# A change to a kernel

A Trainium2 kernel in raw Bass. Each change is traced through the code before it is run; then its result is given, and at the end why.

## The kernel

This version passes the check below. Parts that the changes do not touch are left out, as marked.

~~~python
import itertools
import math
from contextlib import ExitStack
import concourse.bass as bass
from concourse import mybir
F32 = mybir.dt.float32
BF16 = mybir.dt.bfloat16
F16 = mybir.dt.float16
I32 = mybir.dt.int32
ALU = mybir.AluOpType
ACT = mybir.ActivationFunctionType
AX = mybir.AxisListType
# ... lines 13 to 15 left out
WIN = 64
M = IMG * WIN
TILES = M // P
HD = 8
NH = D // HD
# ... lines 21 to 26 left out
GCH = 8
# ... lines 28 to 43 left out
def reach(j):
    share = 16384 / P / TILES
    first, last = GCH * j, GCH * j + GCH
    low = (last + 4.3 * math.sqrt(last)) / share
# ... lines 48 to 55 left out
NSRC = GH * GE + GH
# ... lines 57 to 59 left out
def twice(eng, n, body):
    body(0, 0, True)
    body(1, 1, True)
    with eng.Fori(1, n // 2) as i:
# ... lines 64 to 109 left out
def allocate_constants(mem, a, k):
# ... lines 111 to 114 left out
    k.relbias = mem.sb("relbias", [P, NH, WIN])
# ... lines 116 to 175 left out
def tokenize(nc, mem, a, k, h, xT_all, edges, lists, loads):
# ... lines 177 to 196 left out
    with nc.Block() as block:
        @block.sync
        def _(sp):
# ... lines 200 to 208 left out
            with nc.allow_non_contiguous_dma(reason="bias columns"):
# ... lines 210 to 213 left out
        def _(pool):
# ... lines 215 to 225 left out
            pool.affine_select(k.headmask[:], k.headmask[:], [[-D, 2], [-HD, NH]], ALU.is_ge, 0.0,
# ... lines 227 to 234 left out
            pool.affine_select(k.headmask[:], k.headmask[:], [[D, 2], [HD, NH]], ALU.is_ge, 0.0,
                               base=HD - 1, channel_multiplier=-1).then_inc(masked, 1)
# ... lines 237 to 273 left out
        def _(act):
            for c in range(n):
# ... lines 276 to 278 left out
                act.activation(xT[c % 2][0:D, :].rearrange("k (s j) -> k s j", j=8),
                               pT[c % 2][:].rearrange("k j s -> k s j"), ACT.Copy).then_inc(copied, 1)
            act.wait_ge(bias_turned, 1)
            act.activation(k.relbias[:], bias_ps[:], ACT.Copy)
# ... lines 283 to 313 left out
def normalize(nc, mem, k, h, xn, xT, call, projections, weight=None, out=None, affine=None,
              beside=None, halves=None, offset=None):
    s, xc, sq, xs, pT, pj = k.ln_s, xn, k.big, k.ln_xs, k.ln_pT, k.ln_pj
    step, centered, squared, summed, rooted, inverted, scaled, turned, evacuated, mapped, saved = k.ln_sems
# ... lines 318 to 320 left out
    with nc.Block() as block:
# ... lines 322 to 352 left out
                if g > 1:
                    invert(g - 2)
            if N:
                for c in range(n):
                    save(c)
                    if beside:
                        beside(dve, c)
        @block.gpsimd
        def _(pool):
            for c in range(n):
                pool.wait_ge(inverted, groups + c // 2 + 1)
                if c > 1:
                    pool.wait_ge(turned, chunks + c - 1)
                part = slice(4 * c, 4 * c + 4)
                pool.tensor_tensor(xs[c % 2][:], xc[:, part, :], bc(s[:, 4, part], D), ALU.mult)\
                    .then_inc(scaled, 1)
        @block.scalar
        def _(act):
            def evacuate(c):
                act.wait_ge(turned, chunks + c + 1)
                x = xT[0:D, c * 512:(c + 1) * 512] if halves is None else halves[:, c * 256:(c + 1) * 256]
                if affine is None:
                    ins = act.activation(x, pT[c % 2][:], ACT.Copy)
                else:
                    ins = act.activation(x, pT[c % 2][:], ACT.Identity, bias=affine[:, 1:2], scale=affine[:, 0:1])
                ins.then_inc(evacuated, 1)
            for g in range(G + 3):
                if g < G:
                    part = slice(8 * g, 8 * g + 8)
                    act.wait_ge(centered, groups + g + 1)
                    act.activation(sq[:, part, :], xc[:, part, :], ACT.Square).then_inc(squared, 1)
                if 0 < g <= G:
                    part = slice(8 * g - 8, 8 * g)
                    act.wait_ge(summed, groups + g)
                    act.activation(s[:, 3, part], s[:, 2, part], ACT.Sqrt, bias=k.eps[:, 0:1], scale=1.0 / D)\
                       .then_inc(rooted, 1)
                if g > 2:
                    evacuate(2 * g - 6)
                    evacuate(2 * g - 5)
        @block.tensor
        def _(pe):
            def project(c):
                pe.wait_ge(evacuated, chunks + c + 1)
                if c > 1:
                    pe.wait_ge(saved, projected + c - 1)
                for t in range(4):
                    if halves is None:
                        tile = slice((4 * c + t) * P, (4 * c + t + 1) * P)
                        ins = pe.matmul(pj[c % 2][:, t, 0:N], xT[:, tile], weight)
                    else:
                        half, x = slice(t % 2 * D, (t % 2 + 1) * D), t // 2
                        ins = pe.matmul(pj[c % 2][:, t % 2, x * N:(x + 1) * N],
                                        halves[half, (2 * c + x) * P:(2 * c + x + 1) * P], weight[half])
                ins.then_inc(mapped, 1)
            for c in range(n):
                pe.wait_ge(scaled, chunks + c + 1)
                if c > 1:
                    pe.wait_ge(evacuated, chunks + c - 1)
                for t in range(4 if halves is None else 2):
                    rows = xs[c % 2][:, t, :] if halves is None else \
                        xs[c % 2][:, 2 * t:2 * t + 2, :].rearrange("p t d -> p (t d)")
                    ins = pe.transpose(pT[c % 2][:, t * P:(t + 1) * P], rows, k.ident[:])
                ins.then_inc(turned, 1)
                if N and c > 0:
                    project(c - 1)
            if N:
                project(n - 1)
def window_attention(nc, mem, k, xT, h, edges, lists):
    qk = [mem.sb(f"wa_qk{b}", [P, 2, WIN]) for b in range(2)]
    kbd = [mem.sb(f"wa_kbd{b}", [P, NH, WIN]) for b in range(2)]
    vbd = [mem.sb(f"wa_vbd{b}", [P, 2, NH // 2, 2, HD + 1]) for b in range(2)]
    sc = [mem.sb(f"wa_scores{b}", [P, NH, WIN]) for b in range(2)]
    pr = [mem.sb(f"wa_probs{b}", [P, NH, WIN]) for b in range(2)]
    prT = [mem.sb(f"wa_probsT{b}", [P, NH // 2, P]) for b in range(2)]
    mx = [mem.sb(f"wa_max{b}", [P, NH]) for b in range(2)]
    rs = [mem.sb(f"wa_rsum{b}", [P, NH]) for b in range(2)]
    o = [mem.sb(f"wa_o{b}", [P, D]) for b in range(2)]
    oT = [mem.sb(f"wa_oT{b}", [D + 1, P]) for b in range(2)]
    qkv_ps = [mem.ps("wa_qkv_ps", [P, 512])] * 2
    edges.stage(mem)
# ... lines 433 to 446 stand in the diff
            edges.store_lo(sp)
        @block.gpsimd
        def _(pool):
            def keys(c, b, first):
                pool.wait_ge(qk_ready, c + 1)
                if not first:
                    pool.wait_ge(scores_done, c - 1)
                pool.tensor_tensor(kbd[b][:], bc_at(qk[b][:, 1, :], 1, NH),
                                   bc(k.headmask[:, 0, :], WIN), ALU.mult).then_inc(kbd_ready, 1)
# ... lines 456 to 465 stand in the diff
            shift(n - 1, 1)
        @block.tensor
        def _(pe):
            def qkv(c, b, first):
                if c:
                    pe.wait_ge(qk_ready, c)
                    pe.wait_ge(vbd_ready, c)
                pe.sem_inc(k.pe_passed, 1)
                for r in range(2):
                    half = xT[:, c * P + r * WIN:c * P + (r + 1) * WIN]
                    for j in range(2):
                        pe.matmul(qkv_ps[b][r * D:(r + 1) * D, j * WIN:(j + 1) * WIN],
                                  k.wqkv[:, j * D:(j + 1) * D], half)
                for r in range(2):
                    window = xT[:, c * P + r * WIN:c * P + (r + 1) * WIN]
                    for t in range(2):
                        out = qkv_ps[b][t * WIN:(t + 1) * WIN, 2 * D + r * (D // 2):2 * D + (r + 1) * (D // 2)]
                        ins = pe.matmul(out.rearrange("s (g d) -> s g d", d=HD), window,
                                        k.wqkv[:, 2 * D:3 * D].rearrange("k (g t d) -> k t g d", t=2, d=HD)[:, t])
                ins.then_inc(qkv_done, 1)
            def scores(c, b, first):
# ... lines 487 to 493 stand in the diff
                    ins = pe.matmul(s_ps[b][half], qk[b][half, 0, :], kbd[b][half])
                ins.then_inc(scores_done, 1)
            def turn(c, b, first):
                pe.wait_ge(exp_done, c + 1)
                if not first:
                    pe.wait_ge(probsT_ready, c - 1)
                for g in range(NH // 2):
                    ins = pe.transpose(t_ps[b][:, g, :], pr[b][:, 2 * g:2 * g + 2, :], k.ident[:])
                ins.then_inc(probs_turned, 1)
            def values(c, b, first):
                pe.wait_ge(probsT_ready, c + 1)
                pe.wait_ge(vbd_ready, c + 1)
                if not first:
                    pe.wait_ge(added, c - 1)
                for r in range(2):
                    for g in range(NH // 2):
                        ins = pe.matmul(o_ps[b][r * WIN:(r + 1) * WIN, OW * g:OW * (g + 1)],
                                        prT[b][:, g, r * WIN:(r + 1) * WIN], vbd[b][:, r, g])
                ins.then_inc(o_done, 1)
            def turn_out(c, b):
                pe.wait_ge(o_scaled, c + 1)
                pe.sem_inc(k.pe_passed, 1)
                pe.transpose(o_ps[b][0:D, 128:256], o[b][:], k.ident[:]).then_inc(o_turned, 1)
            def project(c, b):
                pe.wait_ge(oT_ready, c + 1)
                pe.matmul(o_ps[b][:, 256:256 + D], oT[b][:], k.wproj[:]).then_inc(proj_done, 1)
            def step(c, b, first=False, start=False, end=False):
                turn(c, b, first)
                if not end:
                    qkv(c + 2, b, False)
                if not start:
                    turn_out(c - 1, 1 - b)
                values(c, b, first)
                if not start:
                    project(c - 1, 1 - b)
                if not end:
                    scores(c + 2, b, False)
                edges.multiply(pe, c, k)
            pe.wait_ge(ones, 6)
            qkv(0, 0, True)
            qkv(1, 1, True)
            scores(0, 0, True)
            scores(1, 1, True)
            step(0, 0, first=True, start=True)
            step(1, 1, first=True)
            for c in range(2, n - 2):
                step(c, c % 2)
            step(n - 2, 0, end=True)
            step(n - 1, 1, end=True)
            turn_out(n - 1, 1)
            project(n - 1, 1)
        @block.scalar
        def _(act):
            act.wait_ge(zeroed, 2)
            def queries(c, b, first):
                act.wait_ge(qkv_done, c + 1)
                if not first:
                    act.wait_ge(scores_done, c - 1)
                act.activation(qk[b][:].rearrange("d j s -> d (j s)"), qkv_ps[b][:, 0:2 * WIN],
                               ACT.Copy).then_inc(qk_ready, 1)
            def values(c, b, first):
                if not first:
                    act.wait_ge(o_done, c - 1)
                v = qkv_ps[b][:, 2 * D:3 * D].rearrange("s (r g d) -> s r g d", r=2, d=HD)
                for t in range(2):
                    half = slice(t * WIN, (t + 1) * WIN)
                    act.activation(vbd[b][half, :, :, t, 0:HD], v[half], ACT.Copy)\
                       .then_inc((v0_ready, vbd_ready)[t], 1)
            def probs(c, b, first):
                act.wait_ge(shifted, c + 1)
                if not first:
                    act.wait_ge(probs_turned, c - 1)
                act.activation(pr[b][:], sc[b][:], ACT.Exp).then_inc(exp_done, 1)
            def turned(c, b, first):
                act.wait_ge(probs_turned, c + 1)
                if not first:
                    act.wait_ge(o_done, c - 1)
                act.activation(prT[b][:], t_ps[b][:], ACT.Copy).then_inc(probsT_ready, 1)
# ... lines 572 to 578 stand in the diff
                if not start:
                    outT(c - 1, 1 - b)
                if not last:
# ... lines 582 to 594 stand in the diff
            step(n - 1, 1, end=True, last=True)
            outT(n - 1, 1)
# ... lines 597 to 608 stand in the diff
            def scale(c, b, first):
                dve.wait_ge(o_done, c + 1)
                out = o_ps[b][:, 0:NH * (HD + 1)].rearrange("q (h d) -> q h d", d=HD + 1)
                dve.reciprocal(rs[b][:], out[:, :, HD]).then_inc(rsum_done, 1)
                dve.wait_ge(rsum_done, c + 1)
                if not first:
                    dve.wait_ge(o_turned, c - 1)
                dve.tensor_tensor(o[b][:].rearrange("q (h d) -> q h d", d=HD), out[:, :, 0:HD],
                                  bc(rs[b][:], HD), ALU.mult).then_inc(o_scaled, 1)
            def add(c, b):
                dve.wait_ge(proj_done, c + 1)
                dve.tensor_tensor(h[:, bass.ds(c, 1), :].rearrange("p a d -> p (a d)"),
                                  h[:, bass.ds(c, 1), :].rearrange("p a d -> p (a d)"),
                                  o_ps[b][:, 256:256 + D], ALU.add).then_inc(added, 1)
            for b in range(2):
                dve.memset(vbd[b][:], 0.0).then_inc(zeroed, 1)
            dve.wait_ge(zeroed, 2)
            for b in range(2):
                for x in range(2):
                    dve.memset(vbd[b][x * WIN:(x + 1) * WIN, :, :, x, HD:HD + 1], 1.0).then_inc(ones, 1)
                dve.memset(oT[b][D:D + 1, :], 1.0).then_inc(ones, 1)
            for b in range(2):
                bias(b, b, True)
            for c in range(n):
                b = c % 2
                edges.now = c
                for _ in range(3):
                    next(lists, None)
                scale(c, b, c < 2)
                if c > 0:
                    add(c - 1, 1 - b)
                if c + 2 < n:
                    bias(c + 2, b, False)
            add(n - 1, 1)
class EdgeLists:
    def __init__(self, mem, nc):
        self.scratch = mem.sb("edge_scratch", [P, 3 * EC + REST])
        self.src, self.dst = (self.scratch[:, x * EC:x * EC + EC].bitcast(I32) for x in range(2))
        self.room = mem.sb("list_onehots", [P, GCH * P * RING + GCH * RCH * REACH * RING + GCH * RCH * REACH // 2
                                            + 4 * RC], BF16)
        self.keys, self.other = mem.sb("edge_keys", [P, EC]), mem.sb("edge_other", [P, EC])
        self.lasts = self.scratch[:, 2 * EC:3 * EC]
        self.rest = self.scratch[:, 3 * EC:3 * EC + REST]
        self.more, self.eight = mem.sb("edge_more", [P, XC]), mem.sb("edge_eight", [P, 8])
        self.last_found = mem.sb("last_found", [P, LC])
        self.digits = [self.scratch[:, x * LC:x * LC + LC].bitcast(I32) for x in range(2)]
        self.late_digits = [self.room[:].bitcast(F32)[:, 8192 + x * RC:8192 + x * RC + RC].bitcast(I32) for x in range(2)]
        self.last_lo, self.last_hi = mem.sb("last_dst_lo", [P, LC], BF16), mem.sb("last_dst_hi", [P, LC], BF16)
        self.counts, self.before = mem.sb("found_counts", [P, TILES]), mem.sb("found_before", [P, TILES])
        self.low, self.high = mem.sb("reach_low", [P, RC]), mem.sb("reach_high", [P, RC])
        self.lower, self.iota16 = mem.sb("lower_partitions", [P, P]), mem.sb("iota_fp16", [P, P], F16)
        self.iota_rep = mem.sb("iota_fp16_twice", [P, P, 2], F16)
        self.iota_p, self.iota_far = mem.sb("iota_partition", [P, 1]), mem.sb("iota_partition_far", [P, 1])
        self.ones = mem.sb("all_ones", [P, P])
        self.src_index, self.slot_lo = mem.sb("slot_src_index", [P, SC], I32), mem.sb("slot_dst_lo", [P, SC])
        self.near, self.far = (mem.sb(f"slot_{x}_lo", [P, RCHUNKS, SIDE], F16) for x in ("near", "far"))
        self.loT = mem.sb("slot_dst_lo_T", [P, 2, P], BF16)
        self.found = mem.sb("edge_found", [P, RC])
        self.lo_dram = nc.dram_tensor("slot_lo_dram", (SC, P), BF16, kind="Internal").ap()
        self.stat, self.top = mem.sb("edge_stat", [P, 2]), mem.sb("edge_top", [P, 2])
        self.lim = mem.sb("edge_limits", [P, 2], I32)
        self.limits = mem.sb("edge_trips", [P, 2], I32)
        (self.loaded, self.step, self.reduced, self.counted, self.found_more, self.passed, self.filled,
         self.bucketed, self.prefixed, self.move_ready, self.moved, self.decoded, self.turned, self.turned_out,
         self.lo_stored) = (mem.sem("edges_" + x) for x in (
             "loaded", "step", "rest_reduced", "rest_counted", "more_found", "vector_waits_passed", "reach_filled",
             "bucketed", "prefixed", "move_ready", "moved", "decoded", "lo_turned", "lo_turned_out", "lo_stored"))
        self.done = 0
        self.now = -1
    def load(self, sp, edges):
        edges = edges.rearrange("a (p c) -> a p c", p=P)
        sp.dma_start(self.src, edges[0]).then_inc(self.loaded, 16)
        sp.dma_start(self.dst, edges[1]).then_inc(self.loaded, 16)
    def stage(self, mem):
        self.bank = mem.ps("edge_bank", [P, 512])
        room = self.scratch[:, 2 * LC:2 * LC + 10 * RC]
        self.ints = [room[:, x * RC:(x + 1) * RC].bitcast(I32) for x in range(3)]
        self.floats = [room[:, x * RC:(x + 1) * RC] for x in range(3, 8)]
        self.slot = [room[:, x * RC:(x + 1) * RC].bitcast(I32) for x in range(8, 10)]
        room = self.room[:]
# ... lines 689 to 699 left out
    def constants(self, pool):
        for j in range(FOUND_CHUNKS):
            low, high = reach(j)
            part = slice(GCH * j, GCH * j + GCH)
            pool.memset(self.low[:, part], float(low)).then_inc(self.filled, 1)
            pool.memset(self.high[:, part], float(high)).then_inc(self.filled, 1)
# ... lines 706 to 729 left out
    def form(self, dve, k):
        A, B, L = self.keys[:], self.other[:], self.lasts
        rest = self.rest
        dve.wait_ge(self.loaded, 32)
        self.after(dve, dve.tensor_scalar(A, self.src, float(M - 1), 1.0, ALU.min, ALU.add))
        self.after(dve, dve.scalar_tensor_tensor(B, self.dst, float(M), A, ALU.mult, ALU.add))
        yield
        self.after(dve, dve.scalar_tensor_tensor(B, self.dst, float(M), B, ALU.is_lt, ALU.mult))
        yield
        self.after(dve, dve.scalar_tensor_tensor(L, A, float(M), B, ALU.is_equal, ALU.mult))
# ... lines 740 to 779 left out
        for t in range(TILES):
            x, y = columns(t)
            dve.tensor_scalar(self.match[:, t, 0:y - x], bucket[:, x:y], float(t + 1), 0.0, ALU.is_equal, ALU.add,
# ... lines 783 to 918 left out
    def find_more(self, dve):
# ... lines 920 to 922 left out
        self.after(dve, dve.tensor_scalar(lim[:, 1:2], self.top[:, 0:1], float(GX - 1), None, ALU.add))
# ... lines 924 to 929 left out
        with dve.Fori(0, trips) as i:
# ... lines 931 to 937 left out
def graph_router(nc, mem, a, k, hg, edges, lists, xT, ys, gates):
# ... lines 939 to 942 left out
    last, counts = mem.sb("last_row", [P, NSRC]), mem.sb("last_counts", [P, TILES])
# ... lines 944 to 952 left out
    step = mem.sem("nodes_step")
# ... lines 954 to 1008 left out
    (dst_done, dst_taken, added, leaky, shifted, exp_done, weighted, first_part, part_left, second_part, parts_ready,
     summed, taken, finished) = (mem.sem("edge_" + x) for x in (
         "dst_done", "dst_taken", "added", "leaky", "shifted", "exp_done", "weighted", "first_part", "part_left",
# ... lines 1012 to 1018 left out
    (more_step, more_keyed, more_src, more_dst, more_shifted, more_exp, more_ready, more_used) = (
        mem.sem("more_" + x) for x in ("step", "keyed", "src_gathered", "dst_gathered", "shifted", "exp", "ready",
# ... lines 1021 to 1026 left out
    with nc.Block() as block:
        @block.vector
        def _(dve):
# ... lines 1030 to 1035 left out
            def chunk(c):
# ... lines 1037 to 1047 left out
                dve.tensor_tensor(ee[b][:, 0], ee[b][:, 1], ad[b][:, :, GH:NDST], ALU.subtract).then_inc(shifted, 1)
                dve.wait_ge(exp_done, c + 1)
# ... lines 1050 to 1144 left out
            after(dve.tensor_tensor(e[:, 1], dview, bc_at(last[:, W:NSRC], 1, TILES), ALU.add))
# ... lines 1146 to 1151 left out
            for hh in range(GH):
                after(dve.tensor_tensor(from_last[:, :, hh, 0:GE], bc_at(last[:, hh * GE:(hh + 1) * GE], 1, TILES),
                                        bc(from_last[:, :, hh, GE], GE), ALU.mult))
            dve.wait_ge(iota_ready, 2)
            for c in range(RCHUNKS):
# ... lines 1157 to 1172 left out
                if c == MIDDLE:
                    with dve.Fori(0, trips) as i:
# ... lines 1175 to 1179 left out
        def _(pool):
# ... lines 1181 to 1192 left out
            for c in range(RCHUNKS):
# ... lines 1194 to 1196 left out
                if c == MIDDLE + 1:
# ... lines 1198 to 1200 left out
                    with pool.Fori(0, trips) as i:
# ... lines 1202 to 1211 left out
        def _(sp):
# ... lines 1213 to 1222 left out
            sp.dma_start(last[:], bass.AP(srow_dram.tensor, (M - 1) * NSRC, [[0, P], [1, NSRC]]))\
# ... lines 1224 to 1233 left out
        def _(act):
# ... lines 1235 to 1239 left out
            def save(c):
                act.wait_ge(y_done, c + 1)
                act.activation(ys[c % 2][c // 8][:, c // 2 % 4 * 512:(c // 2 % 4 + 1) * 512], y_ps[c % 2][:],
                               ACT.Identity, bias=k.b2_0[:, c % 2:c % 2 + 1]).then_inc(y_saved, 1)
# ... lines 1244 to 1247 left out
            for c in range(RCHUNKS):
                act.wait_ge(shifted, c + 1)
                act.activation(val[c % 2][:, :, :, GE], ee[c % 2][:, 0], ACT.Exp).then_inc(exp_done, 1)
# ... lines 1251 to 1254 left out
                if c == MIDDLE:
                    act.wait_ge(edges.found_more, 3)
                    trips = act.value_load(edges.limits[0:1, 1:2], min_val=1, max_val=XC // GX)
                    with act.Fori(0, trips) as i:
# ... lines 1259 to 1262 left out
        def _(pe):
# ... lines 1264 to 1276 left out
            def sums(c):
# ... lines 1278 to 1281 left out
                for t, first, last in ((0, 0, NEAR), (1, FAR, RCH)):
                    for j in range(first, last):
                        i = j - first
                        ins = pe.matmul(sum_ps[b][:, t].rearrange("p s v -> p (s v)"), onehot[b][t][:, i // 2, :, i % 2],
                                        parts[b][:, j].rearrange("p s v -> p (s v)"), start=j == first,
                                        stop=j == last - 1)
# ... lines 1288 to 1314 left out
            for c in range(RCHUNKS):
# ... lines 1316 to 1324 left out
                if c == MIDDLE:
                    pe.wait_ge(edges.found_more, 3)
                    trips = pe.value_load(edges.limits[0:1, 1:2], min_val=1, max_val=XC // GX)
                    with pe.Fori(0, trips) as i:
# ... lines 1329 to 1354 left out
    with nc.Block() as block:
# ... lines 1356 to 1390 left out
        def _(act):
# ... lines 1392 to 1394 left out
            act.activation(st[:, 3], st[:, 2], ACT.Sqrt, bias=k.eps[:, 0:1], scale=1.0 / W).then_inc(std_ready, 1)
    top = TopTwo(mem, k.lower0, E0, scores, gates, "moe0")
    with nc.Block() as block:
        @block.vector
        def _(dve):
            top.shift(dve)
# ... lines 1401 to 1405 left out
class TopTwo:
    def __init__(self, mem, lower, E, scores, gates, name):
# ... lines 1408 to 1410 left out
        self.step, self.shifted, self.exp_done = (
            mem.sem(f"{name}_choose_{x}") for x in ("step", "shifted", "exp_done"))
# ... lines 1413 to 1418 left out
    def shift(self, dve):
        self.after(dve, dve.tensor_reduce(self.s[:, 0], self.scores[:], AX.X, ALU.max))
        dve.tensor_tensor(self.z[:], self.scores[:], bc(self.s[:, 0], self.E), ALU.subtract).then_inc(self.shifted, 1)
    def exponentials(self, act):
        act.wait_ge(self.shifted, 1)
        act.activation(self.z[:], self.z[:], ACT.Exp).then_inc(self.exp_done, 1)
    def choose(self, dve, tiles):
# ... lines 1426 to 1438 left out
        dve.wait_ge(self.exp_done, 1)
# ... lines 1440 to 1444 left out
def combine(nc, mem, k, ys, gates, h):
# ... lines 1446 to 1456 left out
    with nc.Block() as block:
# ... lines 1458 to 1490 left out
        def _(act):
            for c in range(n):
# ... lines 1493 to 1495 left out
                act.activation(gT[c % 2][:], g_ps[c % 2][:], ACT.Copy).then_inc(copied, 1)
# ... lines 1497 to 1531 left out
def experts(nc, mem, k, x2, logits, gates, h, out):
# ... lines 1533 to 1554 left out
    with nc.Block() as block:
# ... lines 1556 to 1618 left out
        def _(act):
            def gelu(u):
# ... lines 1621 to 1623 left out
                act.activation(hs[u % 2][:], h_ps[u % 2][:], ACT.Gelu, bias=k.b1_1[:, u % E:u % E + 1])\
                   .then_inc(gelu_done, 1)
            def turned(i):
# ... lines 1627 to 1629 left out
                act.activation(gT[i % 2][:], g_ps, ACT.Copy).then_inc(gT_ready, 1)
            def gate(u):
# ... lines 1632 to 1634 left out
                act.activation(G[u % 2][:], G_ps[:], ACT.Copy).then_inc(G_ready, 1)
            top.exponentials(act)
            act.wait_ge(picked, 3)
            act.activation(pick[:].rearrange("r e t (a m) -> r (e t a) m", a=2),
                           bc(pick_small[:].rearrange("r e t a -> r (e t a)"), D), ACT.Copy).then_inc(pick_ready, 1)
# ... lines 1640 to 1651 left out
        def _(dve):
# ... lines 1653 to 1678 left out
            top.shift(dve)
# ... lines 1680 to 1718 left out
def image_attention(nc, mem, k, xT, yT, stats):
# ... lines 1720 to 1722 left out
    sc = [mem.sb(f"ia_scores{b}", [P, 4, WIN]) for b in range(2)]
# ... lines 1724 to 1730 left out
    s_ps = [mem.ps(f"ia_s_ps{b}", [P, 4, WIN]) for b in range(2)]
    t_ps = [mem.ps(f"ia_t_ps{b}", [WIN, 4, P]) for b in range(2)]
    names = ("x_ready", "qk_done", "v_done", "qk_ready", "v_ready", "scores_done", "max_done", "shifted", "exp_done",
             "sum_done", "rsum_done", "probs_done", "turned", "probsT_ready", "o_done", "oT_ready", "y_done",
             "y_saved", "counted", "ones", "xs_zeroed", "oT_zeroed")
    (x_ready, qk_done, v_done, qk_ready, v_ready, scores_done, max_done, shifted, exp_done, sum_done, rsum_done,
# ... lines 1737 to 1739 left out
    def steps(eng, step):
        step(0, 0, True)
        step(1, 1, True)
        with eng.Fori(1, n // 2 - 1) as i:
# ... lines 1744 to 1749 left out
    with nc.Block() as block:
# ... lines 1751 to 1762 left out
            def step(c, b, first):
                if has(c, 2):
                    take(c + 2, b, False)
                if has(c, 1):
                    normal(c + 1, 1 - b, isinstance(c, int) and c == 0)
# ... lines 1768 to 1775 left out
        def _(pe):
# ... lines 1777 to 1793 left out
            def scores(c, b, first):
                pe.wait_ge(qk_ready, c + 1)
                if not first:
                    pe.wait_ge(shifted, c - 1)
                pe.sem_inc(k.pe_passed, 1)
                for p in range(2):
                    for r in range(2):
                        half = slice(r * D, (r + 1) * D)
                        pe.matmul(s_ps[b][half, p, :], qk[b][half, 0, p, :], qk[b][half, 1, p, :])
            def more_scores(b):
                for p in range(2, 4):
                    for r in range(2):
                        half = slice(r * D, (r + 1) * D)
                        ins = pe.matmul(s_ps[b][half, p, :], qk[b][half, 0, p, :], qk[b][half, 1, p, :])
                ins.then_inc(scores_done, 1)
# ... lines 1809 to 1828 left out
            def step(c, b, first):
                turn(c, b, first)
                if has(c, 1):
                    scores(c + 1, 1 - b, isinstance(c, int) and c == 0)
                values_out(c, b)
                if has(c, 1):
                    more_scores(1 - b)
                project(c, b)
                if has(c, 2):
                    queries(c + 2, b, False)
                    values_in(c + 2, b, False)
# ... lines 1840 to 1848 left out
        def _(act):
            def queries(c, b, first):
                act.wait_ge(qk_done, c + 1)
                if not first:
                    act.wait_ge(scores_done, c - 1)
                act.activation(qk[b][:].rearrange("d j a s -> d (j a s)"), qk_ps[b][:], ACT.Copy)\
                   .then_inc(qk_ready, 1)
            def values_in(c, b, first):
# ... lines 1857 to 1859 left out
                act.activation(v[b][:].rearrange("s w d -> s (w d)"), v_ps[b][:], ACT.Copy).then_inc(v_ready, 1)
            def exps(c, b, first):
                act.wait_ge(shifted, c + 1)
                if not first:
                    act.wait_ge(probs_done, c - 1)
                act.activation(ex[b][:], sc[b][:], ACT.Exp, scale=1.0 / D).then_inc(exp_done, 1)
            def turn(c, b, first):
# ... lines 1867 to 1869 left out
                act.activation(prT[b][:], t_ps[b][:], ACT.Copy).then_inc(probsT_ready, 1)
            def output(c, b, first):
# ... lines 1872 to 1874 left out
                act.activation(oT[b][0:D, :], qk_ps[b][0:D, :], ACT.Copy).then_inc(oT_ready, 1)
            def step(c, b, first):
                turn(c, b, first)
                output(c, b, first)
                if has(c, 1):
                    exps(c + 1, 1 - b, isinstance(c, int) and c == 0)
                if has(c, 2):
                    queries(c + 2, b, False)
                    values_in(c + 2, b, False)
# ... lines 1884 to 1890 left out
        def _(dve):
# ... lines 1892 to 1896 left out
            def shift(c, b, first):
                dve.wait_ge(scores_done, c + 1)
                dve.tensor_reduce(mx[b][:], s_ps[b][:], AX.X, ALU.max).then_inc(max_done, 1)
                dve.wait_ge(max_done, c + 1)
                if not first:
                    dve.wait_ge(exp_done, c - 1)
                dve.tensor_tensor(sc[b][:], s_ps[b][:], bc(mx[b][:], WIN), ALU.subtract).then_inc(shifted, 1)
            def sums(c, b, first):
                dve.wait_ge(exp_done, c + 1)
# ... lines 1906 to 1913 left out
            def step(c, b, first):
                if has(c, 1):
                    shift(c + 1, 1 - b, isinstance(c, int) and c == 0)
                    sums(c + 1, 1 - b, isinstance(c, int) and c == 0)
                save(c, b)
                dve.wait_ge(y_saved, c + 1)
                dve.bn_stats(stats[:, bass.ts(c, 6)], yT[:, bass.ts(c, 512)]).then_inc(counted, 1)
            shift(0, 0, True)
            sums(0, 0, True)
            steps(dve, step)
def batch_norm_add(nc, mem, k, xT, yT, stats, h):
# ... lines 1925 to 1929 left out
    step, var_ready, std_ready, scaled, relued, summed, turned, added = (
        mem.sem("bn_" + x) for x in ("step", "var_ready", "std_ready", "scaled", "relued", "summed", "turned", "added"))
    n = 8
    with nc.Block() as block:
        @block.vector
        def _(dve):
# ... lines 1936 to 1941 left out
            def scale(c, b, first):
# ... lines 1943 to 1955 left out
            scale(0, 0, True)
            scale(1, 1, True)
            total(0, 0, True)
            scale(2, 0, False)
            total(1, 1, True)
            scale(3, 1, False)
            with dve.Fori(1, n // 2 - 1) as i:
                for b in range(2):
                    add(2 * i + b - 2, b)
                    total(2 * i + b, b, False)
                    scale(2 * i + b + 2, b, False)
# ... lines 1967 to 1972 left out
        def _(act):
            act.wait_ge(var_ready, 1)
            act.activation(mv[:, 2:3], mv[:, 1:2], ACT.Sqrt, bias=k.eps[0:D, 0:1]).then_inc(std_ready, 1)
            def relu(c, b, first):
# ... lines 1977 to 1979 left out
                act.activation(r[b][:], z[b][:], ACT.Relu, bias=k.bn[:, 1:2]).then_inc(relued, 1)
# ... lines 1981 to 1994 left out
def program(nc, a, out):
    Stage.cooling = []
    with ExitStack() as ctx:
# ... lines 1998 to 2028 left out
        with stage() as em:
            edges = EdgeLists(em, nc)
            ys = [[t[:].rearrange("p t d -> p (t d)") for t in (xn, k.big)], [edges.keys[:], edges.other[:]]]
# ... lines 2032 to 2076 left out
~~~

## The check

Each version is built for the chip and then run in the instruction-level simulator with its race detector on. The run must end, and the outputs must be finite and agree with the reference within bounds. A version can fail by a data race, a semaphore race, a deadlock, NaN or inf, wrong values, a read of memory that it has not written, or a refusal by the build. The simulator fills memory that was never written with NaN and refuses most reads of bytes that still belong to an earlier tile.

## Change 1, to the kernel above

~~~diff
--- before.py
+++ after.py
@@ -433,14 +433,15 @@
     s_ps = [mem.ps(f"wa_s_ps{b}", [P, NH, WIN]) for b in range(2)]
     t_ps = [mem.ps(f"wa_t_ps{b}", [P, NH // 2, P]) for b in range(2)]
     o_ps = [mem.ps(f"wa_o_ps{b}", [P, 512]) for b in range(2)]
-    names = ("qkv_done", "qk_ready", "kbd_ready", "v0_ready", "vbd_ready", "scores_done", "biased",
+    names = ("qkv_done", "qk_ready", "kbd_ready", "v0_ready", "vbd_ready", "scores_done", "scores_read", "biased",
              "max_done", "shifted", "exp_done", "rsum_done", "probs_turned", "probsT_ready",
              "o_done", "o_scaled", "o_turned", "oT_ready", "proj_done", "added", "zeroed", "ones")
-    (qkv_done, qk_ready, kbd_ready, v0_ready, vbd_ready, scores_done, biased, max_done, shifted,
+    (qkv_done, qk_ready, kbd_ready, v0_ready, vbd_ready, scores_done, scores_read, biased, max_done, shifted,
      exp_done, rsum_done, probs_turned, probsT_ready, o_done, o_scaled, o_turned, oT_ready,
      proj_done, added, zeroed, ones) = (mem.sem("wa_" + x) for x in names)
     n = TILES
     OW = 2 * (HD + 1)
+    EARLY = 22
     with nc.Block() as block:
         @block.sync
         def _(sp):
@@ -456,10 +457,20 @@
             def shift(c, b):
                 pool.wait_ge(max_done, c + 1)
                 pool.tensor_tensor(sc[b][:], sc[b][:], bc(mx[b][:], WIN), ALU.subtract).then_inc(shifted, 1)
+            def bias(c, b):
+                pool.wait_ge(scores_read, c + 1)
+                pool.tensor_tensor(sc[b][:], sc[b][:], k.relbias[:], ALU.add).then_inc(biased, 1)
             for b in range(2):
                 keys(b, b, True)
+            for b in range(2):
+                bias(b, b)
             shift(0, 0)
-            with pool.Fori(1, n // 2) as i:
+            with pool.Fori(1, EARLY // 2) as i:
+                for b in range(2):
+                    keys(2 * i + b, b, False)
+                    shift(2 * i + b - 1, 1 - b)
+                    bias(2 * i + b, b)
+            with pool.Fori(EARLY // 2, n // 2) as i:
                 for b in range(2):
                     keys(2 * i + b, b, False)
                     shift(2 * i + b - 1, 1 - b)
@@ -487,7 +498,7 @@
                 pe.wait_ge(qk_ready, c + 1)
                 pe.wait_ge(kbd_ready, c + 1)
                 if not first:
-                    pe.wait_ge(biased, c - 1)
+                    pe.wait_ge(scores_read, c - 1)
                 pe.sem_inc(k.pe_passed, 1)
                 for r in range(2):
                     half = slice(r * D, (r + 1) * D)
@@ -572,7 +583,12 @@
             def outT(c, b):
                 act.wait_ge(o_turned, c + 1)
                 act.activation(oT[b][0:D, :], o_ps[b][0:D, 128:256], ACT.Copy).then_inc(oT_ready, 1)
-            def step(c, b, first=False, start=False, end=False, last=False):
+            def raw(c, b, first):
+                act.wait_ge(scores_done, c + 1)
+                if not first:
+                    act.wait_ge(exp_done, c - 1)
+                act.activation(sc[b][:], s_ps[b][:], ACT.Copy, scale=float(HD) ** -0.5).then_inc(scores_read, 1)
+            def step(c, b, first=False, start=False, end=False, last=False, early=False):
                 turned(c, b, first)
                 if not end:
                     queries(c + 2, b, False)
@@ -582,13 +598,20 @@
                     probs(c + 1, 1 - b, start)
                 if not end:
                     values(c + 2, b, False)
+                if early:
+                    raw(c + 2, b, False)
             for b in range(2):
                 queries(b, b, True)
                 values(b, b, True)
+            for b in range(2):
+                raw(b, b, True)
             probs(0, 0, True)
-            step(0, 0, first=True, start=True)
-            step(1, 1, first=True)
-            with act.Fori(1, n // 2 - 1) as i:
+            step(0, 0, first=True, start=True, early=True)
+            step(1, 1, first=True, early=True)
+            with act.Fori(1, EARLY // 2 - 1) as i:
+                for b in range(2):
+                    step(2 * i + b, b, early=True)
+            with act.Fori(EARLY // 2 - 1, n // 2 - 1) as i:
                 for b in range(2):
                     step(2 * i + b, b)
             step(n - 2, 0, end=True)
@@ -597,12 +620,14 @@
         @block.vector
         def _(dve):
             def bias(c, b, first):
-                dve.wait_ge(scores_done, c + 1)
-                if not first:
+                if c < EARLY:
+                    dve.wait_ge(biased, c + 1)
+                else:
+                    dve.wait_ge(scores_done, c + 1)
                     dve.wait_ge(exp_done, c - 1)
-                dve.scalar_tensor_tensor(sc[b][:], s_ps[b][:], float(HD) ** -0.5, k.relbias[:], ALU.mult,
-                                         ALU.add).then_inc(biased, 1)
-                dve.wait_ge(biased, c + 1)
+                    dve.scalar_tensor_tensor(sc[b][:], s_ps[b][:], float(HD) ** -0.5, k.relbias[:], ALU.mult,
+                                             ALU.add).then_inc(scores_read, 1)
+                    dve.wait_ge(scores_read, c + 1)
                 if not first:
                     dve.wait_ge(shifted, c - 1)
                 dve.tensor_reduce(mx[b][:], sc[b][:], AX.X, ALU.max).then_inc(max_done, 1)
~~~

### Trace

1. The hunks in order.
   - Names: adds semaphore `scores_read` and the constant `EARLY = 22`.
   - Pool: adds `bias(c, b)`, an in-place add of `k.relbias` into `sc[b]`, incrementing `biased`; the Fori is split at `EARLY // 2` = 11.
   - PE: `scores` now waits `scores_read >= c - 1` instead of `biased`.
   - ACT: adds `raw`, a scaled copy from `s_ps[b]` to `sc[b]`, incrementing `scores_read`; `step` gets `early`; the Fori is split at `EARLY // 2 - 1` = 10.
   - DVE: for c < 22 `bias` waits `biased`, then reduces; from 22 on it does the old scale-and-add but increments `scores_read`.

2. Tuple order. Both lists run `scores_done, scores_read, biased, max_done, shifted, exp_done, rsum_done, probs_turned, probsT_ready, o_done, ...` with 22 entries each. No name is shifted against its semaphore. One more semaphore is taken; the allocator lines are left out, so the total cannot be formed.

3. Trip counts. ACT prologue gives raw 0 and 1; steps 0 and 1 give raw 2 and 3; `Fori(1, 10)` has i = 1..9, so c = 2..19 and raw 4..21. That is 22 increments. Pool prologue gives bias 0 and 1; `Fori(1, 11)` has i = 1..10, so bias 2..21, also 22 increments. The second Pool loop starts at i = 11 with keys(22), shift(21), so no shift is skipped or repeated at the seam. ACT's second loop starts at i = 10 with step(20). DVE takes the early branch for c = 0..21. IMG is not printed, but `n` is TILES, 32 in this kernel; the seam at 22 lies inside it.

4. Deadlock at the start? ACT issues queries/values 0 and 1, then raw(0), which waits `scores_done >= 1`. PE runs qkv(0), qkv(1), scores(0), scores(1), needing `qk_ready` and `kbd_ready` up to 2 and `vbd_ready` up to 1. ACT's queries and values precede raw(0), and Pool's keys(0), keys(1) precede its bias(0). So raw(0), raw(1) run, Pool bias(0), bias(1) run, DVE sees `biased` 1 and 2 and raises `max_done` to 2. Pool shift(0) gives `shifted` 1, and ACT probs(0) proceeds.

5. Trip 0. PE: turn(0) on `exp_done` 1, qkv(2), values(0), scores(2) on `scores_read >= 1`. ACT: turned(0), queries(2), probs(1), values(2), raw(2).
   - probs(1) needs `shifted` 2: Pool has keys(2) first, needing `qk_ready` 3, and queries(2) stands before probs(1). Then shift(1) has `max_done` 2.
   - raw(2) needs `scores_done` 3: scores(2) needs `kbd_ready` 3, already issued before shift(1).
   - Pool bias(2) comes after shift(1), on `scores_read` 3; DVE bias(2) then gets `biased` 3 and `shifted >= 1`.

   This trip finishes.

6. Trip 1 and a middle trip. In ACT step(c), outT(c-1) needs PE turn_out(c-1), which needs `o_scaled` c from DVE iteration c-1. probs(c+1) needs shift(c+1), which needs `max_done` c+2 from DVE bias(c+1), also iteration c-1. values(c+2) needs `o_done` c+1; PE values(c) needs `added` c-1, from add(c-2) in iteration c-1. raw(c+2) needs PE scores(c+2), which sits after project(c-1), whose `oT_ready` c comes from outT(c-1), earlier in the same ACT step. With c = 10: DVE has finished iteration 9, so bias(11), scale(9) and add(8) are done, and no request points forward. No cycle exists among the printed waits. `edges.multiply` bodies are left out, but scores(c+2) still precedes multiply(c), so DVE bias(c+2) depends on no later multiply than before.

7. Could the two incrementing engines of `scores_read` be confused? ACT supplies 1..22, DVE 23 on. DVE issues c = 22 only after `wait_ge(biased, 22)` for c = 21 passed. That needs Pool bias(21), which waited `scores_read >= 22`, so all ACT increments have landed. PE scores(22) waits 21 and scores(23) waits 22, both ACT's; scores(24) waits 23, DVE's first. DVE's own wait at c = 22 is for 23, its own. Pool never waits above 22. Every wait has one definite increment that meets it.

8. Races on `sc[b]`. raw(c) writes after `exp_done >= c - 1`, so probs(c-2) has read it; that probs waited `shifted`, which followed the reduce. Pool's add waits `scores_read`, and the reduce waits `biased`. Pool's shift waits `max_done`, which follows `biased`, so the two Pool instructions on `sc[b]` are separated by a semaphore chain. The Trainium skill (GPSIMD Engine Reference) warns that consecutive Pool instructions do not form a barrier between cores; here the chain through DVE supplies the wait. At the seam, DVE writes sc[0] for c = 22 after `exp_done >= 21`, meaning probs(20) is done. Closed.

9. Races on `s_ps[b]`. [P, 8, 64] fp32 is 2 KiB, one bank per b if D = 64. PE scores(c) waits `scores_read >= c - 1`, i.e. the reader of c-2 is finished, ACT or DVE. The reader of c waits `scores_done >= c + 1`, incremented on the last matmul. ACT on one bank with PE on the other is no collision. For c ≥ 22, ACT no longer touches `s_ps`. The `mx[b]` rewrite still waits `shifted >= c - 1`.

10. Did a removed wait carry other ordering? DVE formerly waited `scores_done` and `exp_done`; the new `biased` wait implies both through raw. PE formerly learnt of DVE bias(c) when issuing scores(c+2); values(c) just before waits `added >= c - 1`, which is later DVE progress. For c = 0 and 1, turn(c) on `exp_done >= c + 1` implies DVE bias(c). Nothing is lost.

11. Operands. `k.relbias` [P, NH, WIN] is written by ACT in tokenize's block and was read by DVE in this later block; Pool reads it now, across the same block boundary plus normalize's. All Pool operands are SBUF, so the Pool ban on PSUM is kept. ACT reads PSUM and writes fp32 SBUF. Does a Copy take a scale? The Trainium skill (ScalarE: Activation LUTs) gives `func(scale * in + bias)` and lists multiplying by a constant on this engine; it names no exception for Copy. The value is s * HD^-0.5 + relbias as before, up to rounding.

12. Weighing. The riskiest new access is raw's write of `sc[b]` together with the seam of `scores_read` from ACT to DVE. `act.wait_ge(exp_done, c - 1)` closes the first, and DVE's `wait_ge(biased, 22)` the second. What remains is the unseen semaphore total and the builder's handling of a scaled Copy. The forecast is a pass.

Verdict before the run: it passes the check (chance of passing: 88 in 100).

### Result

The version passed the check. It also gave the right result on a Trainium2 chip.

## Why change 1 passed

A near version deadlocked:

~~~text
DeadlockException: Deadlock detected!
simulate(): machine quiescent with 18 timeline(s) still parked — deadlock:
  Core 0: PL waits for ACT, ACT waits for PL.
  The program has branches, so an instruction said to be still to come may never run.
  Core 0: PL is stuck at I-623 (TensorTensor, kernel.py:462): wa_scores_read (Sem157) is 2 and must be >= 3. ACT I-2124 (Activation, kerne
~~~

From that version to this one:

~~~diff
--- before.py
+++ after.py
@@ -469,6 +469,6 @@
                 for b in range(2):
                     keys(2 * i + b, b, False)
+                    shift(2 * i + b - 1, 1 - b)
                     bias(2 * i + b, b)
-                    shift(2 * i + b - 1, 1 - b)
             with pool.Fori(EARLY // 2, n // 2) as i:
                 for b in range(2):
~~~

The place that could most easily have broken is the Pool order in the early loop, where `shift(2 * i + b - 1, 1 - b)` stands before `bias(2 * i + b, b)`. On ACT, `step(0)` issues `probs(1)` before `raw(2)`. `probs(1)` waits `shifted >= 2`, which comes only from Pool's `shift(1)`. `raw(2)` supplies the third `scores_read`, which Pool's `bias(2)` waits for. With the shift first, `probs(1)` runs, `raw(2)` follows, and `bias(2)` is met. The same order repeats in every early trip.

The near version puts `bias(2)` first. Pool then waits for `scores_read` 3 while `shift(1)` is queued behind it, and ACT waits in `probs(1)` for `shifted` 2 with `raw(2)` behind it. The message matches: "PL waits for ACT, ACT waits for PL", with `wa_scores_read` at 2 and needing 3. The value 2 is exactly the prologue's `raw(0)` and `raw(1)`. The message's ACT part is cut off; that ACT is stopped at `probs(1)` follows from the code.

The deciding rule comes from the code and the message: each engine takes its waits in program order, so two engines must not each place the increment the other needs behind their own wait.

The trace in hindsight. The forecast was right. Step 5 decided it: it placed `probs(1)` before `raw(2)` on ACT and noted that Pool `bias(2)` "comes after shift(1)", the very order the near version reverses. Step 12 named the write of `sc[b]` and the seam as riskiest, and did not name the Pool order.

Step 2 left the semaphore total open because the allocator is not printed, step 3 took `n` as TILES with IMG not printed, and step 12 left a scaled Copy to the builder. The pass settles that the build accepts the added semaphore and the scaled Copy, and the chip run that the result is right there as well.

To carry over. When part of a pipelined step moves to another in-order engine, write out both engines' queues for the first steady trip and check that they do not each place the increment the other needs behind their own wait.
